# A change to a kernel

A Trainium2 kernel in raw Bass. Each change is traced through the code before it is run; then its result is given, and at the end why.

## The inputs

The reference program's inputs, by name, type and shape:

~~~text
x: float32 [2, 256, 128]
ctx_1024: float32 [2, 512, 128]
g_xattn: float32 [1]
g_ffn: float32 [1]
L0_xattn_Wq1: float32 [128, 512]
L0_xattn_Wk1: float32 [128, 512]
L0_xattn_Wv1: float32 [128, 512]
L0_xattn_Wk2: float32 [128, 512]
L0_xattn_Wv2: float32 [128, 512]
L0_xattn_Wo: float32 [512, 128]
L0_xattn_bo: float32 [128]
L0_ffn_gate_w: float32 [128, 8]
L0_ffn_gate_b: float32 [8]
L0_ffn_w1: float32 [8, 128, 512]
L0_ffn_b1: float32 [8, 512]
L0_ffn_w2: float32 [8, 512, 128]
L0_ffn_b2: float32 [8, 128]
L0_ffn_ws1: float32 [128, 512]
L0_ffn_bs1: float32 [512]
L0_ffn_ws2: float32 [512, 128]
L0_ffn_bs2: float32 [128]
~~~

## The kernel

This version passes the check below. Parts that the changes do not touch are left out, as marked.

~~~python
from contextlib import ExitStack
from math import log
import concourse.bass as bass
from concourse import mybir
F32 = mybir.dt.float32
F16 = mybir.dt.float16
ALU = mybir.AluOpType
ACT = mybir.ActivationFunctionType
AX_X = mybir.AxisListType.X
P = 128
B = 2
T1 = 256
T2 = 512
D = 128
HEADS = 8
DH = 64
INNER = HEADS * DH
PAIRS = HEADS // 2
KEYS = T1 + T2
KT = KEYS // P
QT = T1 // P
NT = B * QT
NH = B * HEADS
E = 8
NE = E + 1
HID = 512
HC = HID // P
NW = 6
WK2, WK1, WQ, WV2, WV1, WO = range(NW)
RING = 7
EORDER = [E] + list(range(E))
EPS = 1e-5
S_ACTV = 64.0
S_W = 1024.0
S_SCORE = S_ACTV * S_ACTV
SHIFT_ROW = S_SCORE
P_SCALE = S_ACTV
SHIFT_P = log(P_SCALE) * DH ** 0.5
NONE = -3.0e38
PICKED = 3.0e38
KT2 = 2
UPP = KT // KT2
NPAIR = B * PAIRS
NU = NPAIR * UPP
RINGP = 7
RINGE = 3
CHUNK0 = -(UPP + 1)
DOUBLE0 = 15
FFN0 = NU
NF = B * NE
STEPS = FFN0 + NF + 4
BIAS_STEP = 13
EARLY = 5
EARLY_HI_STEP = (4, 6, 8, 10)
EARLY_LO_STEP = (6, 8, 10, 12)
W1_STEP = {5: FFN0, 6: FFN0 + 1, 7: FFN0 + 4, 8: FFN0 + 5}
W2_STEP = {2: FFN0 + 2, 3: FFN0 + 3, 4: FFN0 + 6, 5: FFN0 + 7, 6: FFN0 + 8, 7: FFN0 + 9, 8: FFN0 + 10}
W1_LATE, W2_LATE = list(W1_STEP), list(W2_STEP)
TAIL_O0, TAIL_O1, TAIL_WO, TAIL_X, TAIL_GATE, TAIL_COMB, TAIL_B2 = TAIL_STAGES = range(7)
TAIL_STEP = [dict(zip(TAIL_STAGES, (16, 17, 19, 22, 23, 28, 29))),
             dict(zip(TAIL_STAGES, (27, 27, 28, 31, 32, 36, 37)))]
COMB_STEP = [26, 35]
IN_BANK6 = [(TAIL_O1, 1), (TAIL_COMB, 0), (TAIL_B2, 0)]
def tail_of(s):
    return [(b, t) for b in range(B) for t in TAIL_STAGES if TAIL_STEP[b][t] == s]
def chunk_of(s):
    p, c = divmod(s - CHUNK0, UPP)
    return (p, c) if 0 <= p < NPAIR else None
def shift_of(s):
    p, r = divmod(s + 1, UPP)
    return p if r == 0 and 0 <= p < NPAIR else None
def values_of(s):
    if s >= NU + 1:
        return NH - 2 + s - (NU + 1) if s <= NU + 2 else None
    p, r = divmod(s - (UPP + 2), UPP)
    return 2 * p + r if p >= 0 and r < 2 and p < NPAIR - 1 else None
PRE = [(("tc", 0), 0), (("tx", 0), 2), (("k", 0, 0), 4), (("q0", 0), 7), (("tx", 1), 6)]
LATE = {
# ... lines 79 to 95 left out
PLACED = PRE + [it for s in sorted(LATE) for it in LATE[s]]
ITEMS = [it for it, _ in PLACED]
BANK = [bank for _, bank in PLACED]
NI = len(ITEMS)
WARM_START, WARM_LAYERNORM, WARM_STEP = 14, 9, 12
HI_BY_DVE = [("q0", 0)]
LO_BY_POOL = [("k", 0, 0), ("v", 0, 0), ("k", 0, 1)]
RAW_SLOT = {("k", 0, 0): 2, ("v", 0, 0): 1, ("k", 0, 1): 2}
EVICTED = [it for it in ITEMS if it not in HI_BY_DVE]
LO_BY_DVE = [it for it in ITEMS if it[0] in ("k", "q", "q0", "v") and it not in LO_BY_POOL]
def late_items(s):
    n = len(PRE) + sum(len(LATE[r]) for r in LATE if r < s)
    return list(range(n, n + len(LATE.get(s, []))))
def items_at(s):
    if s >= 0:
        return late_items(s - 1)
    return [n for r in range(CHUNK0, 0) for n in late_items(r)] if s == -1 else []
def banks_of(n):
    return {BANK[n], BANK[n] + 1} if ITEMS[n][0] == "k" else {BANK[n]}
def last_in(n, bank):
    return max([m for m in range(n) if bank in banks_of(m)], default=None)
def score_buf(u):
    return 0 if u < DOUBLE0 else (u - DOUBLE0 + 1) % 2
def score_before(u):
    return max([v + 1 for v in range(u) if score_buf(v) == score_buf(u)], default=0)
LO_LAST = NU - 1
HB = 3
NHID = 3
FULL32 = [*range(NE), NF - 1]
SPLIT_HID = [k for k in range(NF) if k not in FULL32]
def hid_splits(k):
    return sum(1 for m in SPLIT_HID if m <= k)
def plan_misc():
    uses = []
    for s in range(STEPS):
        if s == BIAS_STEP:
            uses.append(("b1", 0))
        for b, t in tail_of(s):
            uses.append((t, b))
    return {u: n for n, u in enumerate(uses)}
MISC = plan_misc()
def same_bank_before(use):
    return max([n + 1 for u, n in MISC.items() if n < MISC[use] and (u in IN_BANK6) == (use in IN_BANK6)], default=0)
def block_kernel(nc, x, ctx_in, g_xattn, g_ffn, Wq1, Wk1, Wv1, Wk2, Wv2, Wo, bo,
                 gate_w, gate_b, w1, b1, w2, b2, ws1, bs1, ws2, bs2, out):
    stack = ExitStack()
    with stack:
        def sb(name, shape, dt):
            return stack.enter_context(nc.sbuf_tensor(name, shape, dt))
        def sem(name):
            return stack.enter_context(nc.semaphore(name))
# ... lines 147 to 150 left out
        ring = sb("ring", [P, RING, 2, 512], F32)
        wa = sb("wa", [P, NW, 512], F32)
        wf = sb("wf", [P, 2, NE, 2, 512], F16)
# ... lines 154 to 159 left out
        ctx_sb = [wf[:, b, E - 1, :, :].rearrange("p a n -> p (a n)").bitcast(F32).rearrange("p (t d) -> p t d", d=D)
                  for b in range(B)]
        qo = sb("qo", [P, 2, NT, INNER], F16)
        q_nat = qo[:, :, :, :].rearrange("p a (b t) n -> p a b (t n)", b=B).rearrange(
            "p a b (h n) -> p a b h n", h=PAIRS)
        oT = kflat.bitcast(F32)[:, 0:NT * INNER].rearrange("p (t n) -> p t n", t=NT)
        pick_q = sb("pick_q", [P, QT, P], F32)
        ones_row = sb("ones_row", [P, P], F16)
        shift = sb("shift", [P, 2, T1], F16)
        part = sb("part", [P, 2, 2, 2, QT], F32)
        nmax = sb("nmax", [P, 2, P], F32)
        v_hi = sb("v_hi", [P, B * KT, HEADS, DH + 1], F16)
        v_lo = sb("v_lo", [P, B * KT, HEADS, DH], F16)
        p_hi = sb("p_hi", [P, RINGP, 2, KT2 * T1], F16)
        p_lo = sb("p_lo", [P, RINGP, 2, KT2 * T1], F16)
        o_sb = sb("o_sb", [P, NT, INNER], F32)
        xn = sb("xn", [P, NT, D], F32)
        acc = sb("acc", [P, NT, D], F32)
        x2T = sb("x2T", [P, NT * P], F32)
        x2h = sb("x2h", [P, 2, NT * P], F16)
        zeros = sb("zeros", [P, 256], F16)
        ident = sb("ident", [P, P], F32)
        b1_rows = sb("b1_rows", [NE * HC, P], F32)
        b1T = sb("b1T", [P, NE * HC], F32)
        b2_rows = sb("b2_rows", [NE, D], F32)
        gw = sb("gw", [P, E], F32)
        gb = sb("gb", [P, E], F32)
        bo_sb = sb("bo_sb", [P, D], F32)
        gates = sb("gates", [P, 4], F32)
        scales = sb("scales", [P, 2], F32)
        rsum = sb("rsum", [P, NH, QT], F32)
        stats = sb("stats", [P, 2 * NT, 6], F32)
        mv = sb("mv", [P, 2 * NT, 2], F32)
        vare = sb("vare", [P, 2 * NT], F32)
        rstd = sb("rstd", [P, 2 * NT], F32)
        c_mhalf = sb("c_mhalf", [P, 2 * NT], F32)
        c_sw = sb("c_sw", [P, 1], F32)
        c_e = sb("c_e", [P, QT], F32)
        logit = sb("logit", [P, NT, 2 * E], F32)
        top8 = sb("top8", [P, NT, 8], F32)
        pick8 = sb("pick8", [P, NT, 8], F32)
        marked = sb("marked", [P, NT, 2 * E], F32)
        mask = sb("mask", [P, NT, E], F32)
# ... lines 203 to 212 left out
        banks = stack.enter_context(nc.psum_tensor("banks", [P, 8, 512], F32))
        def span(first, n):
            return banks[:, first:first + 2, :].rearrange("p a n -> p (a n)")[:, 0:n]
        def max_bank(p, c):
            return 2 if (p, c) == (0, 1) else 0
        def units(u):
            first = 2 + 2 * score_buf(u)
            return banks[:, first:first + 2, :]
# ... lines 221 to 223 left out
        def tail_bank(b, s):
            return banks[:, 6, :] if (s, b) in IN_BANK6 else misc
# ... lines 226 to 229 left out
        ld_f = [sem(f"ld_f{j}") for j in range(NE)]
# ... lines 231 to 247 left out
        shift_done = sem("shift_done")
        score_ps = sem("score_ps")
        exp_done = sem("exp_done")
        ph_act = sem("ph_act")
        pl_done = sem("pl_done")
        pd_done = sem("pd_done")
        pv_ps = sem("pv_ps")
        o_done = sem("o_done")
        misc_ps = sem("misc_ps")
        misc_hi = sem("misc_hi")
        misc_done = sem("misc_done")
        pick_done, gate_done, gate_sum = sem("pick_done"), sem("gate_done"), sem("gate_sum")
        comb_part, comb_ready = sem("comb_part"), sem("comb_ready")
        scales_done = sem("scales_done")
        e_scaled, e_hi, e_lo = sem("e_scaled"), sem("e_hi"), sem("e_lo")
        ed_lo = sem("ed_lo")
        hh_act = sem("hh_act")
        w1_hi, w1_lo = sem("w1_hi"), sem("w1_lo")
        w2_hi, w2_lo = sem("w2_hi"), sem("w2_lo")
        h_ps = sem("h_ps")
        gelu_done = sem("gelu_done")
        hh_done, hl_done = sem("hh_done"), sem("hl_done")
        y_ps = sem("y_ps")
        y_done = sem("y_done")
        stored = sem("stored")
        x_d = x.rearrange("b (t p) d -> b p t d", p=P)
        ctx_d = ctx_in.rearrange("b (t p) d -> b p t d", p=P)
        out_d = out.rearrange("b (t p) d -> b p t d", p=P)
        w_d = {WK2: Wk2, WK1: Wk1, WQ: Wq1, WV2: Wv2, WV1: Wv1}
        def ring_f(j):
            return ring[:, j % RING]
        def early_part(j):
            return 2 if j < 2 else 1
        def flat(ap):
            return ap.rearrange("p a n -> p (a n)")
        def wait_hi(engine, item):
            if item in HI_BY_DVE:
                engine.wait_ge(q0_hi, HI_BY_DVE.index(item) + 1)
            else:
                engine.wait_ge(item_hi, EVICTED.index(item) + 1)
        def wait_lo(engine, item):
            if item in LO_BY_POOL:
                engine.wait_ge(item_pl, LO_BY_POOL.index(item) + 1)
            else:
                engine.wait_ge(item_lo, LO_BY_DVE.index(item) + 1)
        def wait_read(engine, item):
            if item in LO_BY_POOL:
                engine.wait_ge(item_raw, LO_BY_POOL.index(item) + 1)
            elif item in LO_BY_DVE:
                engine.wait_ge(item_lo, LO_BY_DVE.index(item) + 1)
            else:
                engine.wait_ge(item_hi, EVICTED.index(item) + 1)
        def q_item(b, p):
            return ("q", p) if p > 0 else ("q0", b)
        def ctx_cols(b, t):
            return slice(b * T2 + t * P, b * T2 + (t + 1) * P)
        def item_out(n):
            kind = ITEMS[n][0]
            if kind in ("q0", "tx"):
                return banks[:, BANK[n], 0:T1]
            return span(BANK[n], KEYS) if kind == "k" else banks[:, BANK[n], :]
        def item_halves(item):
            kind = item[0]
            if kind == "k":
                return [k_nat[:, a, item[1], item[2], :] for a in range(2)]
            if kind == "q":
                return [q_nat[:, a, :, item[1], :] for a in range(2)]
            if kind == "q0":
                return [q_nat[:, a, item[1], 0, :] for a in range(2)]
            t = item[1] * KT + item[2]
            return [v_hi[:, t, :, 0:DH], v_lo[:, t, :, :]]
        def item_like(item, ap):
            if item[0] == "q":
                return ap.rearrange("p (b n) -> p b n", b=B)
            if item[0] == "v":
                return ap.rearrange("p (h d) -> p h d", d=DH)
            return ap
        def raw_of(item):
            return prob[:, RAW_SLOT[item], 0:KEYS if item[0] == "k" else INNER]
        block = stack.enter_context(nc.Block())
        @block.sync
        def _(sp):
            def load_a(w):
                if w == WO:
                    sp.dma_start(wa[:, w, :].rearrange("p (c n) -> p c n", n=D),
                                 Wo.rearrange("(c p) n -> p c n", p=P)).then_inc(ld_w[w], 16)
                else:
                    sp.dma_start(wa[:, w, :], w_d[w]).then_inc(ld_w[w], 16)
            def load_f(j):
                e = EORDER[j]
                slot = ring_f(j)
                src1, src2 = (ws1, ws2) if e == E else (w1[e], w2[e])
                if j >= RING:
                    sp.wait_ge(y_ps, j - RING + 1)
                sp.dma_start(slot[:, 0, :], src1).then_inc(ld_f[j], 16)
                sp.dma_start(slot[:, 1, :].rearrange("p (c n) -> p c n", n=D),
                             src2.rearrange("(c p) n -> p c n", p=P)).then_inc(ld_f[j], 16)
            for b in range(B):
                sp.dma_start(x_sb[:, QT * b:QT * b + QT, :], x_d[b]).then_inc(ld_x[b], 16)
# ... lines 347 to 353 left out
            sp.dma_start(gw[:, :], gate_w).then_inc(ld_rows, 16)
            sp.dma_start(b1_rows[0:E * HC, :], b1.rearrange("e (c p) -> (e c) p", p=P)).then_inc(ld_rows, 16)
            sp.dma_start(b1_rows[E * HC:, :], bs1.rearrange("(c p) -> c p", p=P)).then_inc(ld_rows, 16)
            sp.dma_start(b2_rows[0:E, :], b2).then_inc(ld_rows, 16)
            sp.dma_start(b2_rows[E:, :], bs2.rearrange("(a n) -> a n", a=1)).then_inc(ld_rows, 16)
            for j in range(1, NE):
                load_f(j)
            sp.wait_ge(y_done, QT * NE)
            sp.dma_start(out_d[0], acc[:, 0:QT, :]).then_inc(stored, 16)
            for t in range(QT):
                sp.wait_ge(y_done, QT * (NF - 1) + t + 1)
                sp.dma_start(out_d[1][:, t, :], acc[:, QT + t, :]).then_inc(stored, 16)
            sp.wait_ge(stored, 16 * (1 + QT))
        @block.gpsimd
        def _(pool):
            n = 0
            def link(ins):
                nonlocal n
                n += 1
                ins.then_inc(pool_chain, 1)
                pool.wait_ge(pool_chain, n)
            nc.gpsimd.memset(c_mhalf[:, :], -0.5).then_inc(consts, 1)
            link(nc.gpsimd.memset(ident[:, :], 0.0))
            nc.gpsimd.affine_select(out=ident[:, :], in_=ident[:, :], compare_op=ALU.not_equal, fill=1.0,
                                    base=0, pattern=[[-1, P]], channel_multiplier=1).then_inc(consts, 1)
            pool.wait_ge(consts, 2)
            link(nc.gpsimd.memset(pick_q[:, :, :], 0.0))
            for half in range(2):
                link(nc.gpsimd.affine_select(out=pick_q[:, :, :], in_=pick_q[:, :, :], compare_op=ALU.not_equal,
                                             fill=1.0 / SHIFT_ROW, base=-DH * half, pattern=[[-1, QT], [0, P]],
                                             channel_multiplier=1))
            nc.gpsimd.memset(nmax[:, :, :], 0.0).then_inc(consts, 1)
            nc.gpsimd.memset(ones_row[:, :], SHIFT_ROW).then_inc(consts, 1)
            for b in range(B):
                at = slice(QT * b, QT * b + QT)
                pool.wait_ge(var_ready, b + 1)
                nc.gpsimd.tensor_tensor(rstd[:, at], vare[:, at], c_mhalf[:, at], ALU.pow).then_inc(rstd_ready, 1)
            nc.gpsimd.memset(v_hi[:, :, :, DH:DH + 1], S_ACTV).then_inc(consts, 1)
            link(nc.gpsimd.memset(c_sw[:, :], S_W))
            link(nc.gpsimd.memset(c_e[:, :], 2.718281828459045))
            nc.gpsimd.memset(logit[:, :, :], NONE).then_inc(consts, 1)
            nc.gpsimd.memset(pick8[:, :, :], NONE).then_inc(consts, 1)
            nc.gpsimd.memset(comb[:, :, :], 1.0).then_inc(consts, 1)
            def early_hi(j):
                pool.wait_ge(ld_f[j], 32)
                n = early_part(j)
                nc.gpsimd.tensor_tensor(flat(wf[:, 0, EORDER[j], 0:n, :]), flat(ring_f(j)[:, 0:n, :]),
                                        c_sw[:, :].broadcast_to([P, n * 512]), ALU.mult).then_inc(e_hi, 1)
            def early_scaled(j):
                src = ring_f(j).rearrange("p a n -> p (a n)")
                pool.wait_ge(e_hi, j + 1)
                nc.gpsimd.tensor_tensor(src, src, c_sw[:, :].broadcast_to([P, 2 * 512]), ALU.mult).then_inc(e_scaled, 1)
            def early_lo(j):
                pool.wait_ge(e_scaled, j + 1)
                nc.gpsimd.tensor_tensor(wf[:, 1, EORDER[j], :, :].rearrange("p a n -> p (a n)"),
                                        ring_f(j).rearrange("p a n -> p (a n)"),
                                        wf[:, 0, EORDER[j], :, :].rearrange("p a n -> p (a n)"),
                                        ALU.subtract).then_inc(e_lo, 1)
            def item_lo_of(item):
                hi, lo = item_halves(item)
                pool.wait_ge(item_raw, LO_BY_POOL.index(item) + 1)
                nc.gpsimd.tensor_tensor(lo, item_like(item, raw_of(item)), hi, ALU.subtract).then_inc(item_pl, 1)
            def add_bias():
                pool.wait_ge(tanh_done, 1)
                pool.wait_ge(ld_bo, 16)
                link(nc.gpsimd.tensor_scalar(bo_sb[:, :], bo_sb[:, :], gates[:, 2:3], None, ALU.mult))
                pool.wait_ge(xn_ready, NT)
                for t in range(NT):
                    nc.gpsimd.tensor_tensor(x_sb[:, t, :], x_sb[:, t, :], bo_sb[:, :], ALU.add).then_inc(xb_done, 1)
            add_bias()
            item_lo_of(("k", 0, 0))
            item_lo_of(("v", 0, 0))
            early_hi(0)
            item_lo_of(("k", 0, 1))
            early_scaled(0)
            def prob_lo(u):
                pool.wait_ge(ph_act, u + 1)
                nc.gpsimd.tensor_tensor(p_lo[:, u % RINGP, :, :].rearrange("p a n -> p (a n)"), prob[:, u % RINGE, :],
                                        p_hi[:, u % RINGP, :, :].rearrange("p a n -> p (a n)"),
                                        ALU.subtract).then_inc(pl_done, 1)
            for i in range(STEPS):
                if 0 <= i - 1 < LO_LAST:
                    prob_lo(i - 1)
                if i == 1:
                    early_lo(0)
                if i in EARLY_HI_STEP:
                    early_hi(EARLY_HI_STEP.index(i) + 1)
                k = i - FFN0 - 1
                if k in SPLIT_HID:
                    pool.wait_ge(hh_done, hid_splits(k))
                    pool.wait_ge(hh_act, hid_splits(k))
                    nc.gpsimd.tensor_tensor(hid_lo[:, k % HB, :], hid[:, k % NHID, :], hid_hi[:, k % HB, :],
                                            ALU.subtract).then_inc(hl_done, 1)
                for b, s in tail_of(i - 1):
                    if s == TAIL_WO:
                        t = NT + QT * b
                        at = slice(QT * b, QT * b + QT)
                        pool.wait_ge(var_ready, B + b + 1)
                        link(nc.gpsimd.tensor_scalar(vare[:, t:t + QT], mv[:, t:t + QT, 1], EPS, None, ALU.add))
                        link(nc.gpsimd.tensor_tensor(rstd[:, t:t + QT], vare[:, t:t + QT], c_mhalf[:, t:t + QT],
                                                     ALU.pow))
                        link(nc.gpsimd.tensor_scalar(away[:, 0, at], mv[:, t:t + QT, 0], -1.0, None, ALU.mult))
                        nc.gpsimd.tensor_tensor(away[:, 1, at], away[:, 0, at], rstd[:, t:t + QT],
                                                ALU.mult).then_inc(rstd_ready, 1)
                    if s == TAIL_GATE:
                        at = slice(QT * b, QT * b + QT)
                        pool.wait_ge(pick_done, b + 1)
                        link(nc.gpsimd.tensor_tensor(gdiff[:, at], top8[:, at, 1], top8[:, at, 0], ALU.subtract))
                        link(nc.gpsimd.tensor_tensor(gexp[:, at], c_e[:, :], gdiff[:, at], ALU.pow))
# ... lines 463 to 466 left out
                        nc.gpsimd.tensor_tensor(first[:, at, :], first[:, at, :], mask[:, at, :],
                                                ALU.mult).then_inc(gate_done, 1)
        @block.scalar
        def _(act):
            act.dma_start(ctx_sb[0], ctx_d[0]).then_inc(ld_ctx[0], 16)
            act.dma_start(gates[:, 0:1], g_xattn.partition_broadcast(P)).then_inc(ld_small, 16)
            act.dma_start(gates[:, 1:2], g_ffn.partition_broadcast(P)).then_inc(ld_small, 16)
            act.dma_start(bo_sb[:, :], bo.partition_broadcast(P)).then_inc(ld_bo, 16)
            def tanh_gates():
                act.wait_ge(ld_small, 32)
                nc.scalar.activation(gates[:, 2:4], gates[:, 0:2], ACT.Tanh).then_inc(tanh_done, 1)
                act.wait_ge(tanh_done, 1)
                nc.scalar.activation(scales[:, 1:2], gates[:, 3:4], ACT.Copy, scale=1.0 / S_W).then_inc(scales_done, 1)
            def item_of(n):
                item = ITEMS[n]
                act.wait_ge(item_ps, n + 1)
                src = item_out(n)
                if item[0] == "tx":
                    dst, s = xT[:, item[1] * T1:(item[1] + 1) * T1], 1.0
                elif item[0] == "tc":
                    dst, s = cT[:, item[1] * T2:(item[1] + 1) * T2], 1.0
                else:
                    dst, s = item_halves(item)[0], S_ACTV
                    src = item_like(item, src)
                nc.scalar.activation(dst, src, ACT.Copy, scale=s).then_inc(item_hi, 1)
            def raw_item(item):
                n = ITEMS.index(item)
                act.wait_ge(item_hi, EVICTED.index(item) + 1)
                for m, other in enumerate(LO_BY_POOL[:LO_BY_POOL.index(item)]):
                    if RAW_SLOT[other] == RAW_SLOT[item]:
                        act.wait_ge(item_pl, m + 1)
                nc.scalar.activation(raw_of(item), item_out(n), ACT.Copy, scale=S_ACTV).then_inc(item_raw, 1)
            tanh_gates()
            for n in range(len(PRE)):
# ... lines 501 to 504 left out
            def exp_unit(u):
                act.wait_ge(score_ps, u + 1)
                if u >= RINGE:
                    act.wait_ge(pl_done, u - RINGE + 1)
                elif u in RAW_SLOT.values():
                    act.wait_ge(item_pl, max(m + 1 for m, it in enumerate(LO_BY_POOL) if RAW_SLOT[it] == u))
                nc.scalar.activation(prob[:, u % RINGE, :], units(u).rearrange("p a n -> p (a n)"), ACT.Exp,
                                     scale=DH ** -0.5 / S_SCORE).then_inc(exp_done, 1)
            def make_hi(u):
                act.wait_ge(exp_done, u + 1)
                if u >= RINGP:
                    act.wait_ge(pv_ps, 2 * QT * ((u - RINGP) // UPP + 1))
                nc.scalar.activation(p_hi[:, u % RINGP, :, :].rearrange("p a n -> p (a n)"), prob[:, u % RINGE, :],
                                     ACT.Copy).then_inc(ph_act, 1)
            def normal_rows(b):
                act.wait_ge(rstd_ready, B + b + 1)
                for t in range(QT * b, QT * b + QT):
                    nc.scalar.activation(xn[:, t, :], acc[:, t, :], ACT.Identity, bias=away[:, 1, t:t + 1],
                                         scale=rstd[:, NT + t:NT + t + 1]).then_inc(xn_ready, 1)
            def combine(b):
                act.wait_ge(gate_sum, b + 1)
                tiles = slice(QT * b, QT * b + QT)
                for t in range(QT * b, QT * b + QT):
                    nc.scalar.activation(comb[:, t, 0:E], first[:, t, :], ACT.Identity,
                                         scale=gtop[:, t, 0:1]).then_inc(comb_part, 1)
                act.wait_ge(comb_part, QT * (b + 1))
                nc.scalar.activation(comb_g[:, tiles, :], comb[:, tiles, :], ACT.Identity,
                                     scale=gates[:, 3:4]).then_inc(comb_ready, 1)
                nc.scalar.activation(comb_s[:, tiles, :], comb[:, tiles, :], ACT.Identity,
                                     scale=scales[:, 1:2]).then_inc(comb_ready, 1)
            for i in range(CHUNK0, STEPS):
                for b in range(B):
# ... lines 537 to 540 left out
                for b, s in tail_of(i - 1):
                    if s == TAIL_X:
                        act.wait_ge(misc_ps, MISC[(s, b)] + 1)
                        nc.scalar.activation(x2h[:, 0, b * T1:(b + 1) * T1], misc[:, 0:T1], ACT.Copy,
                                             scale=S_ACTV).then_inc(misc_hi, 1)
                if 0 <= i < NU:
                    exp_unit(i)
# ... lines 548 to 552 left out
                if i == -2:
                    raw_item(("k", 0, 1))
                k = i - FFN0
                if 0 <= k < NF:
                    e = EORDER[k % NE]
                    if k < 2:
                        act.wait_ge(pl_done, NU - 2 + k)
                    elif k == 2:
                        act.wait_ge(pd_done, 1)
                    elif k - NHID in FULL32:
                        act.wait_ge(y_ps, k - NHID + 1)
                    else:
                        act.wait_ge(hl_done, hid_splits(k - NHID))
                    for c in range(HC):
                        act.wait_ge(h_ps, HC // 2 * k + c // 2 + 1)
                        nc.scalar.activation(hid[:, k % NHID, c * T1:(c + 1) * T1],
                                             span(2 * (k % 2), HC * T1)[:, c * T1:(c + 1) * T1], ACT.Gelu,
                                             bias=b1T[:, e * HC + c:e * HC + c + 1],
                                             scale=1.0 / (S_ACTV * S_W)).then_inc(gelu_done, 1)
                    if k in SPLIT_HID:
                        act.wait_ge(y_ps, k - HB + 1)
                        act.wait_ge(gelu_done, HC * (k + 1))
                        cols = slice(HC // 2 * T1, HC * T1)
                        nc.scalar.activation(hid_hi[:, k % HB, cols], hid[:, k % NHID, cols], ACT.Copy).then_inc(hh_act, 1)
                for j in W1_LATE:
                    if W1_STEP[j] == i:
                        act.wait_ge(ld_f[j], 32)
                        nc.scalar.activation(wf[:, 0, EORDER[j], 0, :], ring_f(j)[:, 0, :], ACT.Copy,
                                             scale=S_W).then_inc(w1_hi, 1)
                for j in W2_LATE:
                    if W2_STEP[j] == i:
                        act.wait_ge(ld_f[j], 32)
                        nc.scalar.activation(wf[:, 0, EORDER[j], 1, :], ring_f(j)[:, 1, :], ACT.Copy,
                                             scale=S_W).then_inc(w2_hi, 1)
        @block.vector
        def _(dve):
            n_chain = 0
            n_mhi = 0
            def mark(ins):
                nonlocal n_chain
                n_chain += 1
                ins.then_inc(dve_chain, 1)
            def settle():
                dve.wait_ge(dve_chain, n_chain)
            def link(ins):
                mark(ins)
                settle()
            def row_statistics(src, first, tiles):
                for t in range(tiles):
                    mark(nc.vector.bn_stats(stats[:, first + t, :], src[:, t, :]))
# ... lines 603 to 612 left out
                nc.vector.tensor_scalar(vare[:, first:first + tiles], mv[:, first:first + tiles, 1], EPS, None,
                                        ALU.add).then_inc(var_ready, 1)
            def normalise_rows(src, first, tiles, phase):
                dve.wait_ge(rstd_ready, phase)
                for t in range(tiles):
                    nc.vector.tensor_scalar(xn[:, (first + t) % NT, :], src[:, t, :], mv[:, first + t, 0:1],
                                            rstd[:, first + t:first + t + 1], ALU.subtract,
                                            ALU.mult).then_inc(xn_ready, 1)
            def item_of(n):
                item = ITEMS[n]
                if item not in LO_BY_DVE:
                    return
                wait_hi(dve, item)
                hi, lo = item_halves(item)
                nc.vector.scalar_tensor_tensor(out=lo, in0=item_like(item, item_out(n)), scalar=S_ACTV, in1=hi,
                                               op0=ALU.mult, op1=ALU.subtract).then_inc(item_lo, 1)
            nc.vector.memset(zeros[:, :], 0.0).then_inc(zeros_ready, 1)
            for b in range(B):
                dve.wait_ge(ld_x[b], 16)
# ... lines 632 to 635 left out
            dve.wait_ge(item_ps, n + 1)
            nc.vector.tensor_scalar(item_halves(ITEMS[n])[0], item_out(n), S_ACTV, None, ALU.mult).then_inc(q0_hi, 1)
            item_of(n)
            def part_max(p, c):
                dve.wait_ge(max_ps, UPP * p + c + 1)
                if c < QT:
                    first = max_bank(p, c)
                    src, dst = banks[:, first:first + 2, :], part[:, p % 2, 0, :, c]
                else:
                    src, dst = banks[:, 0:2, :].rearrange("p h (q n) -> p h q n", q=QT), part[:, p % 2, 1, :, :]
                nc.vector.tensor_reduce(dst, src, AX_X, ALU.max).then_inc(part_done, 1)
            def whole_max(p):
                if p == 0:
                    dve.wait_ge(consts, 4)
                dve.wait_ge(part_done, UPP * (p + 1))
                nc.vector.tensor_reduce(nmax[:, p % 2, :].rearrange("p (h n) -> p h n", h=2)[:, :, 0:QT],
                                        part[:, p % 2, :, :, :].rearrange("p a h q -> p h q a"), AX_X, ALU.max,
                                        negate=True).then_inc(nmax_done, 1)
            def shift_out(p):
                dve.wait_ge(shift_ps, p + 1)
                if p >= 2:
                    dve.wait_ge(score_ps, UPP * (p - 1))
                nc.vector.scalar_tensor_tensor(
                    out=shift[:, p % 2, :].rearrange("p (q n) -> p q n", q=QT),
                    in0=shift_ps_rows.unsqueeze(1).broadcast_to([P, QT, P]), scalar=SHIFT_P * SHIFT_ROW,
                    in1=pick_q[:, :, :], op0=ALU.add, op1=ALU.mult).then_inc(shift_done, 1)
            def reciprocals(j):
                dve.wait_ge(pv_ps, QT * (j + 1))
                mark(nc.vector.reciprocal(rsum[:, j, :], o_ps[:, :, DH]))
            def normalise(j):
                b, h = divmod(j, HEADS)
                settle()
                nc.vector.tensor_tensor(o_sb[:, QT * b:QT * b + QT, h * DH:(h + 1) * DH], o_ps[:, :, 0:DH],
                                        rsum[:, j, :].unsqueeze(2).broadcast_to([P, QT, DH]),
                                        ALU.mult).then_inc(o_done, 1)
            def lo_of_misc(dst, hi, n, src=misc):
                nc.vector.scalar_tensor_tensor(out=dst, in0=src[:, 0:n], scalar=S_ACTV, in1=hi, op0=ALU.mult,
                                               op1=ALU.subtract).then_inc(misc_done, 1)
            def gate_sums(b):
                tiles = slice(QT * b, QT * b + QT)
                dve.wait_ge(gate_done, b + 1)
                link(nc.vector.tensor_reduce(gsum[:, tiles], first[:, tiles, :], AX_X, ALU.add))
                nc.vector.reciprocal(gtop[:, tiles, 0], gsum[:, tiles]).then_inc(gate_sum, 1)
            def tail(b, s):
# ... lines 680 to 688 left out
                elif s == TAIL_WO:
                    dve.wait_ge(xb_done, NT)
                    dve.wait_ge(tanh_done, 1)
                    nc.vector.scalar_tensor_tensor(
                        out=acc[:, tiles, :].rearrange("p t d -> p (t d)"), in0=misc[:, 0:QT * D],
                        scalar=gates[:, 2:3], in1=x_sb[:, tiles, :].rearrange("p t d -> p (t d)"),
                        op0=ALU.mult, op1=ALU.add).then_inc(misc_done, 1)
                    dve.wait_ge(misc_done, MISC[(s, b)] + 1)
                    row_statistics(acc[:, tiles, :], NT + QT * b, QT)
# ... lines 698 to 714 left out
                elif s == TAIL_COMB:
                    nc.vector.tensor_copy(combT[:, cols], tail_bank(b, s)[0:NE, 0:T1]).then_inc(misc_done, 1)
                elif s == TAIL_B2:
                    if TAIL_STEP[b][s] + 1 > FFN0 + 3:
                        dve.wait_ge(y_done, QT * (TAIL_STEP[b][s] + 1 - FFN0 - 3))
                    nc.vector.scalar_tensor_tensor(
                        out=acc[:, tiles, :].rearrange("p t d -> p (t d)"), in0=tail_bank(b, s)[:, 0:QT * D],
                        scalar=gates[:, 3:4], in1=acc[:, tiles, :].rearrange("p t d -> p (t d)"),
                        op0=ALU.mult, op1=ALU.add).then_inc(misc_done, 1)
                    dve.wait_ge(misc_done, MISC[(s, b)] + 1)
            def last_lo(u):
                dve.wait_ge(ph_act, u + 1)
                nc.vector.tensor_tensor(p_lo[:, u % RINGP, :, :].rearrange("p a n -> p (a n)"), prob[:, u % RINGE, :],
                                        p_hi[:, u % RINGP, :, :].rearrange("p a n -> p (a n)"),
                                        ALU.subtract).then_inc(pd_done, 1)
            def expert_lo(j, part):
                e = EORDER[j]
                return nc.vector.scalar_tensor_tensor(
                    out=flat(wf[:, 1, e, part, :]), in0=flat(ring_f(j)[:, part, :]), scalar=S_W,
                    in1=flat(wf[:, 0, e, part, :]), op0=ALU.mult, op1=ALU.subtract)
            for i in range(CHUNK0, STEPS):
                k = i - FFN0 - 1
                if k in SPLIT_HID:
                    dve.wait_ge(y_ps, k - HB + 1)
                    dve.wait_ge(gelu_done, HC * k + HC // 2)
                    cols = slice(0, HC // 2 * T1)
                    nc.vector.tensor_copy(hid_hi[:, k % HB, cols], hid[:, k % NHID, cols]).then_inc(hh_done, 1)
                if i >= 0:
                    for n in items_at(i):
# ... lines 744 to 761 left out
                if i < 0:
                    for n in items_at(i):
                        item_of(n)
                k = i - FFN0 - 3
                if 0 <= k < NF:
                    b, e = k // NE, EORDER[k % NE]
                    dve.wait_ge(y_ps, k + 1)
                    if k % NE == 0:
                        dve.wait_ge(comb_ready, 2 * (b + 1))
                    weight = comb_g if k in FULL32 and k % NE > 0 else comb_s
                    for t in range(QT):
                        if k >= 1:
                            dve.wait_ge(y_done, QT * (k - 1) + t + 1)
                        nc.vector.scalar_tensor_tensor(
                            out=acc[:, QT * b + t, :], in0=banks[:, 4 + k % 2, t * D:(t + 1) * D],
                            scalar=weight[:, QT * b + t, e:e + 1], in1=acc[:, QT * b + t, :],
                            op0=ALU.mult, op1=ALU.add).then_inc(y_done, 1)
                if i in EARLY_LO_STEP:
                    j = EARLY_LO_STEP.index(i) + 1
                    dve.wait_ge(e_hi, j + 1)
                    expert_lo(j, slice(0, early_part(j))).then_inc(ed_lo, 1)
                for j in W1_LATE:
                    if W1_STEP[j] == i - 1:
                        dve.wait_ge(w1_hi, W1_LATE.index(j) + 1)
                        expert_lo(j, slice(0, 1)).then_inc(w1_lo, 1)
                for j in W2_LATE:
                    if W2_STEP[j] == i - 1:
                        dve.wait_ge(w2_hi, W2_LATE.index(j) + 1)
                        expert_lo(j, slice(1, 2)).then_inc(w2_lo, 1)
                if i == BIAS_STEP:
                    dve.wait_ge(misc_ps, MISC[("b1", 0)] + 1)
                    nc.vector.tensor_copy(b1T[:, :], misc[:, 0:NE * HC]).then_inc(misc_done, 1)
        @block.tensor
        def _(pe):
            def three(dst, w, a, start=True, stop=True):
                nc.tensor.matmul(dst, w[0], a[0], start=start, stop=False)
                nc.tensor.matmul(dst, w[0], a[1], start=False, stop=False)
                return nc.tensor.matmul(dst, w[1], a[0], start=False, stop=stop)
            def keep_warm(n, bank):
                for _ in range(n):
                    nc.tensor.matmul(banks[:, bank, 0:256], zeros[:, 0:P], zeros[:, :],
                                     start=True, stop=True)
# ... lines 804 to 806 left out
            def read_out(n, banks):
                for m in sorted({last_in(n, bank) for bank in banks} - {None}):
                    wait_read(pe, ITEMS[m])
# ... lines 810 to 854 left out
            for n in range(len(PRE)):
                item_of(n)
            def q_of(p, half, hl, cols):
                b, pp = divmod(p, PAIRS)
                return q_nat[DH * half:DH * half + DH, hl, b, pp, cols]
            def k_of(p, half, hl, cols):
                b, pp = divmod(p, PAIRS)
                return k_nat[DH * half:DH * half + DH, hl, b, pp, cols]
# ... lines 863 to 886 left out
            def shift_row(p):
                pe.wait_ge(nmax_done, p + 1)
                if p == 0:
                    read_out(NI, [6])
                nc.tensor.transpose(shift_ps_rows, nmax[:, p % 2, :], ident[:, :]).then_inc(shift_ps, 1)
            def scores(u):
                p, third = divmod(u, UPP)
# ... lines 894 to 926 left out
            def bank_free(use):
                if same_bank_before(use) > 0:
                    pe.wait_ge(misc_done, same_bank_before(use))
                elif use not in IN_BANK6:
                    read_out(NI, [7])
# ... lines 932 to 958 left out
            def tail(b, s):
# ... lines 960 to 989 left out
                else:
                    for q in range(QT):
                        at = b * T1 + q * P
                        last = nc.tensor.matmul(tail_bank(b, s)[:, q * D:(q + 1) * D], combT[:, at:at + P], b2_rows[:, :],
                                                start=True, stop=True)
                last.then_inc(misc_ps, 1)
            for i in range(CHUNK0, STEPS):
                if 0 <= i < NU:
                    scores(i)
                k = i - FFN0
                if 0 <= k < NF:
                    b, e = k // NE, EORDER[k % NE]
                    if k == 0:
                        pe.wait_ge(part_done, UPP * NPAIR)
                    if k == 1:
                        pe.wait_ge(exp_done, NU)
                    if k >= 2:
                        pe.wait_ge(gelu_done, HC * (k - 1))
                    if k == 0:
                        pe.wait_ge(e_lo, 1)
                    elif k < EARLY:
                        pe.wait_ge(ed_lo, k)
                    elif k < NE:
                        pe.wait_ge(w1_lo, k - EARLY + 1)
                    if k % NE == 0:
                        pe.wait_ge(misc_done, MISC[(TAIL_X, b)] + 1)
                    tok = slice(b * T1, (b + 1) * T1)
                    for c in range(HC):
                        cols = slice(c * P, (c + 1) * P)
                        last = three(span(2 * (k % 2), HC * T1)[:, c * T1:(c + 1) * T1],
                                     (wf[:, 0, e, 0, cols], wf[:, 1, e, 0, cols]),
                                     (x2h[:, 0, tok], x2h[:, 1, tok]))
                        if c % 2 == 1:
                            last.then_inc(h_ps, 1)
                if values_of(i) is not None:
                    values(values_of(i))
                if shift_of(i) is not None:
                    shift_row(shift_of(i))
                if chunk_of(i) is not None:
                    max_chunk(*chunk_of(i))
                for n in late_items(i):
                    item_of(n)
                if i == -2:
                    pe.wait_ge(part_done, 2)
                    keep_warm(WARM_STEP, 2)
                k = i - FFN0 - 2
                if 0 <= k < NF:
                    e = EORDER[k % NE]
                    if k in FULL32:
                        pe.wait_ge(ld_f[k % NE], 32)
                        pe.wait_ge(gelu_done, HC * (k + 1))
                    else:
                        if k % NE in W2_LATE:
                            pe.wait_ge(w2_lo, W2_LATE.index(k % NE) + 1)
                        pe.wait_ge(hl_done, hid_splits(k))
                    if k >= 2:
                        pe.wait_ge(y_done, QT * (k - 1))
                    for q in range(QT):
                        for c in range(HC):
                            at = c * T1 + q * P
                            cols = slice(c * P, (c + 1) * P)
                            if k in FULL32:
                                last = nc.tensor.matmul(banks[:, 4 + k % 2, q * D:(q + 1) * D],
                                                        hid[:, k % NHID, at:at + P], ring_f(k % NE)[:, 1, cols],
                                                        start=(c == 0), stop=(c == HC - 1))
                                continue
                            last = three(banks[:, 4 + k % 2, q * D:(q + 1) * D],
                                         (hid_hi[:, k % HB, at:at + P], hid_lo[:, k % HB, at:at + P]),
                                         (wf[:, 0, e, 1, cols], wf[:, 1, e, 1, cols]),
                                         start=(c == 0), stop=(c == HC - 1))
                    last.then_inc(y_ps, 1)
                if i == BIAS_STEP:
                    pe.wait_ge(ld_rows, 96)
                    bank_free(("b1", 0))
                    nc.tensor.transpose(misc[:, 0:NE * HC], b1_rows[:, :],
                                        ident[0:NE * HC, 0:NE * HC]).then_inc(misc_ps, 1)
                for b, s in tail_of(i):
                    tail(b, s)
_INS = ['x', 'ctx_1024', 'g_xattn', 'g_ffn', 'L0_xattn_Wq1', 'L0_xattn_Wk1', 'L0_xattn_Wv1', 'L0_xattn_Wk2',
        'L0_xattn_Wv2', 'L0_xattn_Wo', 'L0_xattn_bo', 'L0_ffn_gate_w', 'L0_ffn_gate_b', 'L0_ffn_w1', 'L0_ffn_b1',
        'L0_ffn_w2', 'L0_ffn_b2', 'L0_ffn_ws1', 'L0_ffn_bs1', 'L0_ffn_ws2', 'L0_ffn_bs2']
_OUTS = [((B, T1, D), 'float32')]
def kernel(**inputs):
# ... lines 1073 to 1078 left out
    for name in _INS:
        a = _np.ascontiguousarray(inputs[name])
        arrays[f"in_{name}_dram"] = a
        args.append(nc.dram_tensor(f"in_{name}_dram", a.shape, _mybir.dt.from_np(a.dtype), kind="ExternalInput").ap())
    for i, (shape, dtype) in enumerate(_OUTS):
        dt = _mybir.dt.from_np(_np.dtype(dtype))
        args.append(nc.dram_tensor(f"out_{i}_dram", shape, dt, kind="ExternalOutput").ap())
# ... lines 1086 to 1090 left out
~~~

## The check

Each version is built for the chip and then run in the instruction-level simulator with its race detector on. The run must end, and the outputs must be finite and agree with the reference within bounds. A version can fail by a data race, a semaphore race, a deadlock, NaN or inf, wrong values, a read of memory that it has not written, or a refusal by the build. The simulator fills memory that was never written with NaN and refuses most reads of bytes that still belong to an earlier tile.

## Change 1, to the kernel above

~~~diff
--- before.py
+++ after.py
@@ -50,9 +50,10 @@
 NF = B * NE
 STEPS = FFN0 + NF + 4
 BIAS_STEP = 13
-EARLY = 5
-EARLY_HI_STEP = (4, 6, 8, 10)
-EARLY_LO_STEP = (6, 8, 10, 12)
+H32 = (1, 2, 3, 4)
+EARLY = 1 + len(H32)
+H32_SPLIT = [(1, 0), (2, 0), (1, 1), (3, 0), (4, 0)]
+H32_STEP = [FFN0 + 2, FFN0 + 3, FFN0 + 5, FFN0 + 6, FFN0 + 7]
 W1_STEP = {5: FFN0, 6: FFN0 + 1, 7: FFN0 + 4, 8: FFN0 + 5}
 W2_STEP = {2: FFN0 + 2, 3: FFN0 + 3, 4: FFN0 + 6, 5: FFN0 + 7, 6: FFN0 + 8, 7: FFN0 + 9, 8: FFN0 + 10}
 W1_LATE, W2_LATE = list(W1_STEP), list(W2_STEP)
@@ -260,7 +261,7 @@
         comb_part, comb_ready = sem("comb_part"), sem("comb_ready")
         scales_done = sem("scales_done")
         e_scaled, e_hi, e_lo = sem("e_scaled"), sem("e_hi"), sem("e_lo")
-        ed_lo = sem("ed_lo")
+        h32_hi, h32_scaled, h32_lo = sem("h32_hi"), sem("h32_scaled"), sem("h32_lo")
         hh_act = sem("hh_act")
         w1_hi, w1_lo = sem("w1_hi"), sem("w1_lo")
         w2_hi, w2_lo = sem("w2_hi"), sem("w2_lo")
@@ -276,8 +277,6 @@
         w_d = {WK2: Wk2, WK1: Wk1, WQ: Wq1, WV2: Wv2, WV1: Wv1}
         def ring_f(j):
             return ring[:, j % RING]
-        def early_part(j):
-            return 2 if j < 2 else 1
         def flat(ap):
             return ap.rearrange("p a n -> p (a n)")
         def wait_hi(engine, item):
@@ -396,9 +395,8 @@
             nc.gpsimd.memset(comb[:, :, :], 1.0).then_inc(consts, 1)
             def early_hi(j):
                 pool.wait_ge(ld_f[j], 32)
-                n = early_part(j)
-                nc.gpsimd.tensor_tensor(flat(wf[:, 0, EORDER[j], 0:n, :]), flat(ring_f(j)[:, 0:n, :]),
-                                        c_sw[:, :].broadcast_to([P, n * 512]), ALU.mult).then_inc(e_hi, 1)
+                nc.gpsimd.tensor_tensor(flat(wf[:, 0, EORDER[j], :, :]), flat(ring_f(j)),
+                                        c_sw[:, :].broadcast_to([P, 2 * 512]), ALU.mult).then_inc(e_hi, 1)
             def early_scaled(j):
                 src = ring_f(j).rearrange("p a n -> p (a n)")
                 pool.wait_ge(e_hi, j + 1)
@@ -409,6 +407,18 @@
                                         ring_f(j).rearrange("p a n -> p (a n)"),
                                         wf[:, 0, EORDER[j], :, :].rearrange("p a n -> p (a n)"),
                                         ALU.subtract).then_inc(e_lo, 1)
+            def split_after_use(m):
+                j, half = H32_SPLIT[m]
+                hi, lo, src = wf[:, 0, EORDER[j], half, :], wf[:, 1, EORDER[j], half, :], ring_f(j)[:, half, :]
+                if half == 0:
+                    pool.wait_ge(h_ps, HC // 2 * (j + 1))
+                else:
+                    pool.wait_ge(y_ps, j + 1)
+                nc.gpsimd.tensor_tensor(hi, src, c_sw[:, :].broadcast_to([P, 512]), ALU.mult).then_inc(h32_hi, 1)
+                pool.wait_ge(h32_hi, m + 1)
+                nc.gpsimd.tensor_tensor(src, src, c_sw[:, :].broadcast_to([P, 512]), ALU.mult).then_inc(h32_scaled, 1)
+                pool.wait_ge(h32_scaled, m + 1)
+                nc.gpsimd.tensor_tensor(lo, src, hi, ALU.subtract).then_inc(h32_lo, 1)
             def item_lo_of(item):
                 hi, lo = item_halves(item)
                 pool.wait_ge(item_raw, LO_BY_POOL.index(item) + 1)
@@ -436,8 +446,8 @@
                     prob_lo(i - 1)
                 if i == 1:
                     early_lo(0)
-                if i in EARLY_HI_STEP:
-                    early_hi(EARLY_HI_STEP.index(i) + 1)
+                if i in H32_STEP:
+                    split_after_use(H32_STEP.index(i))
                 k = i - FFN0 - 1
                 if k in SPLIT_HID:
                     pool.wait_ge(hh_done, hid_splits(k))
@@ -568,7 +578,7 @@
                         nc.scalar.activation(hid[:, k % NHID, c * T1:(c + 1) * T1],
                                              span(2 * (k % 2), HC * T1)[:, c * T1:(c + 1) * T1], ACT.Gelu,
                                              bias=b1T[:, e * HC + c:e * HC + c + 1],
-                                             scale=1.0 / (S_ACTV * S_W)).then_inc(gelu_done, 1)
+                                             scale=1.0 if k in H32 else 1.0 / (S_ACTV * S_W)).then_inc(gelu_done, 1)
                     if k in SPLIT_HID:
                         act.wait_ge(y_ps, k - HB + 1)
                         act.wait_ge(gelu_done, HC * (k + 1))
@@ -776,10 +786,6 @@
                             out=acc[:, QT * b + t, :], in0=banks[:, 4 + k % 2, t * D:(t + 1) * D],
                             scalar=weight[:, QT * b + t, e:e + 1], in1=acc[:, QT * b + t, :],
                             op0=ALU.mult, op1=ALU.add).then_inc(y_done, 1)
-                if i in EARLY_LO_STEP:
-                    j = EARLY_LO_STEP.index(i) + 1
-                    dve.wait_ge(e_hi, j + 1)
-                    expert_lo(j, slice(0, early_part(j))).then_inc(ed_lo, 1)
                 for j in W1_LATE:
                     if W1_STEP[j] == i - 1:
                         dve.wait_ge(w1_hi, W1_LATE.index(j) + 1)
@@ -1007,18 +1013,23 @@
                         pe.wait_ge(gelu_done, HC * (k - 1))
                     if k == 0:
                         pe.wait_ge(e_lo, 1)
-                    elif k < EARLY:
-                        pe.wait_ge(ed_lo, k)
+                    elif k in H32:
+                        pe.wait_ge(ld_f[k], 32)
                     elif k < NE:
                         pe.wait_ge(w1_lo, k - EARLY + 1)
+                    elif k - NE in H32:
+                        pe.wait_ge(h32_lo, H32_SPLIT.index((k - NE, 0)) + 1)
                     if k % NE == 0:
                         pe.wait_ge(misc_done, MISC[(TAIL_X, b)] + 1)
                     tok = slice(b * T1, (b + 1) * T1)
                     for c in range(HC):
                         cols = slice(c * P, (c + 1) * P)
-                        last = three(span(2 * (k % 2), HC * T1)[:, c * T1:(c + 1) * T1],
-                                     (wf[:, 0, e, 0, cols], wf[:, 1, e, 0, cols]),
-                                     (x2h[:, 0, tok], x2h[:, 1, tok]))
+                        dst = span(2 * (k % 2), HC * T1)[:, c * T1:(c + 1) * T1]
+                        if k in H32:
+                            last = nc.tensor.matmul(dst, ring_f(k)[:, 0, cols], x2T[:, tok], start=True, stop=True)
+                        else:
+                            last = three(dst, (wf[:, 0, e, 0, cols], wf[:, 1, e, 0, cols]),
+                                         (x2h[:, 0, tok], x2h[:, 1, tok]))
                         if c % 2 == 1:
                             last.then_inc(h_ps, 1)
                 if values_of(i) is not None:
@@ -1041,6 +1052,8 @@
                     else:
                         if k % NE in W2_LATE:
                             pe.wait_ge(w2_lo, W2_LATE.index(k % NE) + 1)
+                        elif (k % NE, 1) in H32_SPLIT:
+                            pe.wait_ge(h32_lo, H32_SPLIT.index((k % NE, 1)) + 1)
                         pe.wait_ge(hl_done, hid_splits(k))
                     if k >= 2:
                         pe.wait_ge(y_done, QT * (k - 1))
~~~

### Trace

1. The diff, in order.
 - Constants: `H32`=(1,2,3,4), `EARLY`=5 as before. `H32_SPLIT` has five entries at `H32_STEP` = 26, 27, 29, 30, 31 (UPP=3, NPAIR=8, so FFN0=NU=24; NF=18).
 - Semaphores: `ed_lo` goes; `h32_hi`, `h32_scaled`, `h32_lo` come.
 - `early_part` goes. `early_hi` converts both halves and is left with its one call, j=0.
 - New Pool function `split_after_use`: writes `wf` hi and lo, and scales a half of `ring_f(j)` in place.
 - Pool loop: five `split_after_use` calls replace four `early_hi` calls.
 - Scalar: Gelu scale is 1.0 for k in 1..4.
 - Vector: the early `expert_lo` block goes, with its `e_hi` waits.
 - PE first layer: k in 1..4 takes one matmul from `ring_f(k)[:, 0, cols]` and `x2T`; k=10..13 wait on `h32_lo`.
 - PE second layer: k=10 waits on `h32_lo` for (1,1).

2. Expert 0's path. Before, `early_part(0)` was 2, so `early_hi(0)` touched both halves already. `e_hi` now reaches 1 only. `early_scaled(0)` waits `e_hi` ≥ 1, `early_lo(0)` waits `e_scaled` ≥ 1, and PE waits `e_lo` ≥ 1. No printed wait asks for `e_hi` ≥ 2 now that the Vector block is removed. This closes.

3. First-layer operands for k=1..4. `ring_f(k)[:, 0, cols]` is [128,128] F32 and `x2T[:, tok]` is [128,256] F32, both in SBUF; the output is 256 fp32 columns inside one bank, since each `span` bank takes two values of c. The weights come by DMA and PE waits `pe.wait_ge(ld_f[k], 32)`, which is both 16-counts of that expert's own semaphore. The writer of `x2T` lies in the left-out part of `tail`; k=0 has waited on `MISC[(TAIL_X, 0)] + 1` earlier in the same PE stream. Whether that count covers `x2T` is not printed, so nothing is inferred against it.

4. Is the scale consistent? The old product carried S_ACTV from `x2h` and S_W from `wf`, removed by 1/(S_ACTV·S_W). The raw weights times raw `x2T` need 1.0, and `k in H32` is false for k=10..13, which use the split operands. With each `matmul` at `start=True, stop=True`, no partial sum is left. This closes.

5. Semaphore arithmetic of the splits. Entries m=0..4 are (1,0), (2,0), (1,1), (3,0), (4,0). PE at k=10 waits `h32_lo` ≥ 1, k=11 ≥ 2, k=12 ≥ 4, k=13 ≥ 5; the second layer of k=10 waits ≥ 3. Pool alone increments, and it waits `h32_hi` ≥ m+1 and `h32_scaled` ≥ m+1 between its operations, so hi is complete before the in-place scaling and the scaling before the subtract. The GPSIMD page of the Trainium skill bids such waits only across cores' partitions; here they are present anyway. This closes.

6. Can the new Pool waits block? At i=26 Pool waits `h_ps` ≥ 4, supplied by PE k=1 at step 25. At i=29 it waits `y_ps` ≥ 2, supplied by the second layer of k=1 at PE step 27. At i=31 it waits `h_ps` ≥ 10, supplied by k=4 at step 28. Pool's next duties are the b=1 tail at i=29 and 33 and the `hl_done` work from i=34. PE first needs `h32_lo` at k=10, step 34. No cycle shows.

7. Does Pool scale a ring half while PE still reads it? For half 0, `h_ps` ≥ 2(j+1) covers all four c of expert j. For half 1, `y_ps` ≥ j+1 covers the fp32 second layer that reads `ring_f(1)[:, 1, cols]`. Scalar and Vector read half 1 of slots 2..8 for `W2_STEP`; Pool takes half 0 of slots 2, 3, 4. Against PE, Scalar and Vector the halves are ordered or disjoint for j=2..4.

8. Who else writes these slots? RING=7, and `ring_f(j)` is `ring[:, j % RING]`. The loader runs `for j in range(1, NE): load_f(j)`, so j=7 refills slot 0 and j=8 refills slot 1, the slot of expert j=1. The unchanged guard is `if j >= RING: sp.wait_ge(y_ps, j - RING + 1)`. For j=8 that is `y_ps` ≥ 2, after which two DMAs write `slot[:, 0, :]` and `slot[:, 1, :]`.

9. Is the refill of slot 1 ordered with Pool's use of it? For m=2, (1,1), Pool waits `pool.wait_ge(y_ps, j + 1)`, also `y_ps` ≥ 2. The same increment releases both the SP DMA that writes expert 8's second-layer weights into `ring[:, 1, 1, :]` and the Pool operations that read that half, write it scaled, and read it again. SP has no wait on `h32_hi`, `h32_scaled` or `h32_lo`; Pool has no wait on `ld_f[8]`. Nothing orders either way.

10. Half 0 of slot 1 as well: (1,0) starts on `h_ps` ≥ 4, and the DMA starts on `y_ps` ≥ 2. PE's second layer of k=1 waits `ld_f[1]` and `gelu_done` ≥ 8, with nothing from Pool, so `y_ps` can reach 2 without the three operations of (1,0) having finished. That pair is unordered too, though it may be apart in time.

11. Did the old code have this hole? There j=1 was converted at Pool step 4 with `early_part(1)` = 2, and Vector's lo at step 6. The second was waited on by PE through `ed_lo` ≥ 1 before k=1, so `y_ps` ≥ 2 implied both had finished. The deleted `pe.wait_ge(ed_lo, k)` was that chain; the new `pe.wait_ge(ld_f[k], 32)` does not replace it.

12. Remaining effects. Expert 8 reads slot 1: Scalar `W1_STEP[8]`=29 and `W2_STEP[8]`=34, Vector's `expert_lo` one step after each, PE's fp32 second layer at k=8 and k=17. These wait `ld_f[8]` ≥ 32 (Vector through `w1_hi` and `w2_hi`) but not Pool's in-place multiplication by 1024, so the half can be altered under them, and expert 1's lo can be built from expert 8's weights. Slot 0's refill by j=7 has no such user: `e_lo` ≥ 1 precedes PE's k=0. Slots 2, 3, 4 are never refilled.

13. Weighing. Wrong values from step 12 depend on timing, whereas the unordered pair on `ring[:, 1, 1, :]`, and on half 0, exists on every schedule, since only `y_ps` ≥ 2 gates the refill. No hang or illegal operand was found earlier. The forecast is a data race reported between the reload of ring slot 1 for expert 8 and the Pool's late split of expert 1.

Verdict before the run: it fails with a data race (chance of passing: 4 in 100).

### Result

The version failed with a data race.

~~~text
RaceCondition: Single-core race (core 0)
WRITE(ring) without proper synchronization with prior op READ(ring) which is Pool instruction #68, but this WRITE is only synchronized with Pool instructions through #59. The current op is SDMA packets on HWDGE queue of SP (qSPDynamicHW) engines 0,1,2,3,4,5,6,7,8,9,10,11,12,13,14,15 (#31 on engine 0).
Prior Instruction I-219 :  PL TensorTensor wait:S[h32_scaled]>=1 out=[dt.float16@wf_set+9216:[[18432, 128], [1, 512]]] in=[dt.float32@ring_set+1024:[[7168, 128], [1, 512]], dt.float16@wf_set:[[18432, 128], [1, 512]]] op=AluOpType.subtract  update:S[h32_lo]++1
Current Instruction I-85 :  SP DMACopy wait:S[y_ps]>=2 out=[dt.float32@ring_set+1024:[[7168, 128], [1, 512]]] in=[dt.float32@in_L0_ffn_w1_dram_set+458752:[[512, 128], [1, 512]]] queue=qSPDynamicHW mode=Copy oob_is_err=True cce_op=AluOpType.bypass single_packet=False ant_dge_precooked=True  update:S[ld_f8]+=16
~~~

## Trying a fix

Step 10 found it: I-219 is the subtract of split (1, 0), reading `ring_set+1024`; I-85, expert 8's first-half reload, waits only for `S[y_ps]>=2`. Step 9 names the other half. `load_f(8)` must wait for both splits: `h32_lo` ≥ 3.

~~~diff
--- before.py
+++ after.py
@@ -339,4 +339,6 @@
                 if j >= RING:
                     sp.wait_ge(y_ps, j - RING + 1)
+                if j - RING in H32:
+                    sp.wait_ge(h32_lo, max(m + 1 for m, it in enumerate(H32_SPLIT) if it[0] == j - RING))
                 sp.dma_start(slot[:, 0, :], src1).then_inc(ld_f[j], 16)
                 sp.dma_start(slot[:, 1, :].rearrange("p (c n) -> p c n", n=D),
~~~

For j=8 the new wait is `h32_lo` ≥ 3, the subtract of (1, 1), so every Pool access to slot 1 precedes both DMAs. The risk is a deadlock: Scalar waits for `ld_f[8]` at step 29. Pool reaches (1, 1) after `y_ps` ≥ 2, which needs only Gelu results of k=0 and 1, so no cycle shows. The left-out writer of `x2T` and the accuracy of the result remain smaller doubts. Chance of passing: 89 in 100.

The patched version passed the check.

The run confirms that both reloads of slot 1 can follow Pool's splits without deadlock; the patched version was not run on a chip. The patch cures the fault. For half 0 it orders more than is needed: besides `y_ps` that DMA needs only `h32_lo` ≥ 1, and it could be gated apart.

"needs only Gelu results of k=0 and 1" is too narrow: PE also waits on `e_lo`, `misc_done` and `ld_f[1]` to `ld_f[3]`, none of which needs `load_f(8)`. "Expert 8" in the try means j=8, whose weights are `w1[7]` and `w2[7]`, since `EORDER[8]` is 7; the trace also uses j as the expert's number.

## Why change 1 failed

In this kernel a slot of `ring` may be refilled only after a wait that implies all its readers and writers have finished. Before the change, PE's `ed_lo` wait made `y_ps` ≥ 2 imply that Pool's and Vector's conversions of slot 1 had finished.

The rule comes from the message and the code's semaphores. The Trainium skill's architecture overview says engines synchronise only through semaphores and calls unsynchronised access to one memory a real hazard, so a chip could get corrupted weights; not run.

The trace in hindsight. The forecast was right. Steps 8 to 11 decided it; step 10's pair, half 0, is the one reported. Step 9's half 1 is unordered by the same printed waits, but the message does not name it and no run tested it alone.

Step 7 is false in "half 1 of slots 2..8": `RING = 7` gives slots 0 to 6; 2..8 are values of j, of which 7 and 8 sit in slots 0 and 1.

Step 12 says of k=8 and k=17 "but not Pool's in-place multiplication". For k=17 PE has already waited `h32_lo` ≥ 3 at k=10, after both halves of slot 1 were scaled. For k=8, and for Scalar's read at step 34, an order seems to come through `rstd_ready` too: Pool raises it for b=1 at i=29, after split (1, 1), and `normal_rows(1)` waits for it; the call and the use of its result lie in left-out lines. Wrong values remain possible, because Pool may scale the reloaded weights before these reads.

Steps 3 and 4 lean on the left-out writer of `x2T`. The patched version leaves those reads and the Gelu scale as they were, and it passed.

To carry over. When a change moves an engine's reads or in-place writes of a ring slot to after its first use, check whether the slot's refill wait still implies that engine has finished, since a deleted wait on another engine may have been carrying that order.
